# A change to a kernel

A Trainium2 kernel in raw Bass. Each change is traced through the code before it is run; then its result is given, and at the end why.

## The inputs

From the reference program:

~~~python
kernel_name = 'mk_flamingo_gated_d2_seqx_r4_02be8a'
~~~

The reference program's inputs, by name, type and shape:

~~~text
x: float32 [4, 512, 256]
ctx_1024: float32 [4, 64, 256]
g_xattn: float32 [2]
g_ffn: float32 [2]
L0_xattn_Wq: float32 [256, 256]
L0_xattn_Wk: float32 [256, 256]
L0_xattn_Wv: float32 [256, 256]
L0_xattn_Wo: float32 [256, 256]
L0_ffn_gate_w: float32 [8, 256]
L0_ffn_W1: float32 [8, 256, 1024]
L0_ffn_b1: float32 [8, 1024]
L0_ffn_W2: float32 [8, 1024, 256]
L0_ffn_b2: float32 [8, 256]
L0_ffn_sW1: float32 [256, 1024]
L0_ffn_sb1: float32 [1024]
L0_ffn_sW2: float32 [1024, 256]
L0_ffn_sb2: float32 [256]
L1_xattn_Wq: float32 [256, 256]
L1_xattn_bq: float32 [256]
L1_xattn_Wk: float32 [256, 256]
L1_xattn_bk: float32 [256]
L1_xattn_Wv: float32 [256, 256]
L1_xattn_bv: float32 [256]
L1_xattn_ln_gamma: float32 [256]
L1_xattn_ln_beta: float32 [256]
L1_ffn_Wr: float32 [256, 8]
L1_ffn_W1: float32 [8, 256, 1024]
L1_ffn_b1: float32 [8, 1024]
L1_ffn_W2: float32 [8, 1024, 256]
L1_ffn_b2: float32 [8, 256]
~~~

## The kernel

This version passes the check below. Parts that the changes do not touch are left out, as marked.

~~~python
from contextlib import ExitStack
import numpy as np
import concourse.bass as bass
from concourse import mybir
F32 = mybir.dt.float32
F16 = mybir.dt.float16
BF16 = mybir.dt.bfloat16
I32 = mybir.dt.int32
U8 = mybir.dt.uint8
ACT = mybir.ActivationFunctionType
ALU = mybir.AluOpType
AX = mybir.AxisListType.X
P = 128
B, S, D = 4, 512, 256
SC, H, DH = 64, 16, 16
E, F = 8, 1024
T = B * S
TT = T // P
TB = S // P
DC = D // P
FC = F // P
HP = H // 2
SHARED = E
ROUTED = (2 * T + E * (P - 1)) // P
# ... lines 25 to 27 left out
EPS = 1e-5
SLOT = 4 * 2048
SRING = 4
RAW = 2
RAW1 = RAW + 4
def constants():
    p = np.arange(P)
    c = {}
    c["before"] = (p[:, None] < p[None, :]) * 1.0
# ... lines 37 to 43 stand in the diff
    c["full"] = np.broadcast_to(P * np.arange(TT), (P, TT))
# ... lines 45 to 50 stand in the diff
        at += v.shape[1]
# ... lines 52 to 57 stand in the diff
         "L1_xattn_bv", "L1_xattn_ln_gamma", "L1_xattn_ln_beta", "L1_ffn_Wr", "L1_ffn_W1", "L1_ffn_b1",
         "L1_ffn_W2", "L1_ffn_b2"]
def build(nc, a, const, out):
    with ExitStack() as ctx:
        def sb(name, shape, dt):
            return ctx.enter_context(nc.sbuf_tensor(name, shape, dt))
        def sem(name):
            return ctx.enter_context(nc.semaphore(name))
        def dram(name, shape, dt):
            return nc.dram_tensor(name, shape, dt, kind="Internal").ap()
# ... lines 68 to 70 left out
        kv_bias_dram = dram("kv_bias_dram", [P, B * D], F32)
        weights = sb("weights", [P, E + 1, SLOT], F16)
# ... lines 73 to 79 stand in the diff
            return const_early[:, at:at + n] if at < EARLY else const_sb[:, at - EARLY:at - EARLY + n]
        ident = cst("ident")
        ident16 = sb("ident16", [P, P], F16)
        before16 = sb("before16", [P, P], BF16)
        ones16 = sb("ones16", [P, P], BF16)
        gates = sb("gates", [P, 6], F32)
        b1_cols = [sb(f"b1_cols{n}", [P, FC, E + 1 - n], F32) for n in range(2)]
        gate_cols = sb("gate_cols", [P, 2, DC, E], F32)
# ... lines 88 to 95 stand in the diff
        pick = [sb(f"pick{k}", [P, TT, E], F32) for k in range(2)]
# ... lines 97 to 102 stand in the diff
        gather_row = sb("gather_row", [P, ROUTED + 1], I32)
        add_row = sb("add_row", [P, ROUTED + 1], I32)
        gather_now = sb("gather_now", [P, 2], I32)
# ... lines 106 to 114 left out
        x_sb = x_arena[:, :].rearrange("p (t d) -> p t d", t=TT)
# ... lines 116 to 122 left out
        work = sb("work", [P, 4096], F32)
        xln = work[:, 0:2048].rearrange("p (k t d) -> p k t d", k=2, t=TB)
        xlnT = work[:, 2048:4096].rearrange("p (k c s) -> p k c s", k=2, c=DC)
# ... lines 126 to 137 left out
        k_pair = row_arena[:, 2088:3112].bitcast(F16).rearrange("p (l c b m) -> p l c b m", l=2, c=DC, b=B)
        v_pair = row_arena[:, 3112:4136].bitcast(F16).rearrange("p (l b d) -> p l b d", l=2, b=B)
# ... lines 140 to 146 stand in the diff
        q_pair = att[:, 6144:7168].bitcast(F16).rearrange("p (l c s) -> p l c s", l=2, c=DC)
        o_pair = [att[:, at:at + 1024].bitcast(F16).rearrange("p (l c s) -> p l c s", l=2, c=DC) for at in (7168, 5120)]
# ... lines 149 to 156 left out
        ctxT = pre[:, 6144:6656].rearrange("p (c s) -> p c s", c=DC)
        bq_wide = pre[:, 7168:7424].rearrange("p (c m) -> p c m", c=DC)
# ... lines 159 to 165 left out
        from_tile = [w[:, 0:TT * (ROUTED + 2)].rearrange("p (t i) -> p t i", t=TT) for w in scratch]
        tile_hot = [w[:, 704:704 + TT * (ROUTED + 1)].bitcast(F16).rearrange("p (k t i) -> p k t i", k=2, t=TT) for w in scratch]
        row_hot = [w[:, 1408:1408 + TT * P].bitcast(F16).rearrange("p (k t r) -> p k t r", k=2, t=TT) for w in scratch]
        late = row_arena[:, :]
        kvm = late[:, 0:2048].rearrange("p (b c e) -> p b c e", b=B, c=DC)
# ... lines 171 to 182 stand in the diff
        in_const, in_ctx, in_w, in_w1, in_few, in_bias, in_sb2 = (sem(n) for n in ("in_const", "in_ctx", "in_w", "in_w1", "in_few", "in_bias", "in_sb2"))
        in_x = [sem(f"in_x{b}") for b in range(B)]
        in_raw = [sem(f"in_raw{k}") for k in range(RAW + 12)]
        padded = sem("padded")
        pad_ready = sem("pad_ready")
        consts_ready = sem("consts_ready")
        g_ready = sem("g_ready")
        var_ready, rstd_ready = sem("var_ready"), sem("rstd_ready")
        dve_step = sem("dve_step")
        pe_setup, dve_setup, act_setup = sem("pe_setup"), sem("dve_setup"), sem("act_setup")
        kv_stored = sem("kv_stored")
        ln_done, tp_done, xlnT_ready, xlnT_used = sem("ln_done"), sem("tp_done"), sem("xlnT_ready"), sem("xlnT_used")
        x_hi, x_pair_ready = sem("x_hi"), sem("x_pair_ready")
        q_done, q_hi, q_ready = sem("q_done"), sem("q_hi"), sem("q_ready")
# ... lines 197 to 203 stand in the diff
        late_in = sem("late_in")
        logits_done = sem("logits_done")
        diff_ready, sig_ready = sem("diff_ready"), sem("sig_ready")
        picked_ready, count_done, routed = sem("picked_ready"), sem("count_done"), sem("routed")
        rows_hi, rows_lo = sem("rows_hi"), sem("rows_lo")
        x_stored = [[sem(f"x_stored{n}_{b}") for b in range(B)] for n in range(2)]
        s_turned, s_xT_ready, s_up_done, s_gelu_done = sem("s_turned"), sem("s_xT_ready"), sem("s_up_done"), sem("s_gelu_done")
# ... lines 211 to 217 stand in the diff
        out_stored = sem("out_stored")
        def per_layer(name):
            return [sem(f"{name}_{n}") for n in range(2)]
# ... lines 221 to 235 left out
        def split_to(n, u, low):
            e, m, half = unit(n, u)
            if m == 0:
                at = 2048 * low + 1024 * half
                return weights[:, e, at:at + 1024].rearrange("p (g d) -> p g d", d=D)
            at = 4096 + 2048 * half
# ... lines 242 to 244 left out
        AHEAD = 8
        PLACE = 12
# ... lines 247 to 251 left out
        def raw_at(n, u):
# ... lines 253 to 255 left out
            e, at = (PLACE // 4 - 1 + (k - RAW) // 4, (k - RAW) % 4) if n == 0 else (SHARED, k - RAW - AHEAD)
# ... lines 257 to 282 left out
        def tile_loop(eng, n, body):
            assert ROUTED % 2 == 1
            last = body(0, 0, 0, None)
            body(1, 0, 1, last)
            with eng.Fori(0, (ROUTED - 3) // 2) as t:
                last = body(2 * t + 2, t + 1, 0, None)
# ... lines 289 to 297 left out
        ATTENTION_SPLITS = 4 * 4
        def attention_splits(b):
            at = [ATTENTION_SPLITS * i // (2 * B) for i in range(2 * B + 1)]
            return range(at[2 * b], at[2 * b + 1]), range(at[2 * b + 1], at[2 * b + 2])
        def attention1_splits(b):
            first, count = RAW1, unit_count[1] - RAW1
# ... lines 304 to 310 left out
        x_rows = a["x"].rearrange("b s d -> (b s) d")
        def batch_of(rows, b):
# ... lines 313 to 319 stand in the diff
                sp.dma_start(w_in[:, w, :, :], attend0_src(w).rearrange("(c p) i -> p c i", p=P)).then_inc(ready, 16)
            def load_x(b):
                sp.dma_start(x_sb[:, TB * b:TB * b + TB, :], batch_of(x_rows, b)).then_inc(in_x[b], 16)
# ... lines 323 to 329 left out
            sp.dma_start(gate_cols[:, 1, :, :], a["L1_ffn_Wr"].rearrange("(c p) e -> p c e", p=P)).then_inc(in_few, 16)
# ... lines 331 to 334 left out
            sp.dma_start(gates[:, 0:2], a["g_xattn"].partition_broadcast(P)).then_inc(in_bias, 16)
            sp.dma_start(gates[:, 2:4], a["g_ffn"].partition_broadcast(P)).then_inc(in_bias, 16)
            load_x(2)
            load_x(3)
            for w in range(4, 7):
# ... lines 340 to 346 stand in the diff
                    split_done(sp, 0, unit_count[0] - 1)
                elif n == 1 and u < RAW1:
                    sp.wait_ge(s_down_done, B * FC)
# ... lines 350 to 352 left out
                if e == SHARED:
                    src = (a["L0_ffn_sW1"], a["L0_ffn_sW2"])[m]
                else:
                    src = a[f"L{n}_ffn_W{m + 1}"][e, :, :]
                if m == 0:
                    sp.dma_start(raw_at(n, u).rearrange("p g d -> p (g d)"), src[half * P:half * P + P, :]).then_inc(in_raw[raw_no(n, u)], 16)
                else:
# ... lines 360 to 367 stand in the diff
                load_unit(0, u)
# ... lines 369 to 375 left out
            def store_rows(n):
                sp.wait_ge(words_ready, n + 1)
# ... lines 378 to 386 left out
            def load_ahead():
# ... lines 388 to 390 left out
                sp.dma_start(kvm.rearrange("p b c e -> p (b c e)"), kv_dram).then_inc(late_in, 16)
# ... lines 392 to 397 stand in the diff
            for u in range(26, 28):
# ... lines 399 to 420 left out
        def _(pool):
# ... lines 422 to 424 left out
            nc.gpsimd.memset(minus_half[:, :], -0.5).then_inc(consts_ready, 1)
            pool.wait_ge(consts_ready, 4)
# ... lines 427 to 433 stand in the diff
                hi = rows_out[:, TB * b:TB * b + TB, 0:D]
                nc.gpsimd.tensor_tensor(rows_out[:, TB * b:TB * b + TB, D:2 * D], xln[:, s % 2, :, :], hi, ALU.subtract).then_inc(rows_lo, 1)
            def shared_low(m):
                pool.wait_ge(s_hi_done, m + 1)
                nc.gpsimd.tensor_tensor(s_pair[:, m % SRING, 1, :], s_hid[:, m % 2, :], s_pair[:, m % SRING, 0, :], ALU.subtract).then_inc(s_lo_done, 1)
            def ffn_rows(n):
# ... lines 440 to 454 left out
                def add(j, k):
# ... lines 456 to 474 left out
                pool.wait_ge(row_in[1][n], 16 * ((ROUTED + 1) // 2))
            def split(n, u):
                pool.wait_ge(scaled, sum(by_pool(n, v) for v in range(u + 1)))
                nc.gpsimd.tensor_tensor(split_to(n, u, 1), raw_at(n, u), split_to(n, u, 0), ALU.subtract).then_inc(split_lo[1], 1)
            def probs_low(n):
# ... lines 480 to 508 stand in the diff
            expert_at = [pe.alloc_register(f"expert_at{k}") for k in range(2)]
            w1_at = [[[BlockAddress(f"w1_at{f}_{c}_{l}", 2048 * l + 1024 * c + P * f, P, True) for l in range(2)]
                      for c in range(DC)] for f in range(FC)]
            w2_at = [BlockAddress(f"w2_at{f}", 4096 + 2 * D * f, 2 * D, False) for f in range(FC)]
            pe.wait_ge(in_const, 32)
# ... lines 514 to 517 left out
            m.then_inc(pe_setup, 1)
            def weight_turned(i, w):
                for c in range(DC):
                    for o in range(DC):
                        m = nc.tensor.transpose(bank[i][:, c * D + o * P:c * D + o * P + P], w_in[:, w, o, c * P:c * P + P], ident)
                return m
            pe.wait_ge(in_w, 16 * 4)
# ... lines 525 to 530 stand in the diff
                for f in range(FC):
                    at = 128 * n + f * ne
                    nc.tensor.transpose(bank[7][:, at:at + ne], b1_rows[n][0:ne, f * P:f * P + P], ident[0:ne, 0:ne])
            for c in range(DC):
# ... lines 535 to 568 stand in the diff
                return nc.tensor.matmul(out, lhs[1], rhs[0], start=False, stop=last)
# ... lines 570 to 578 left out
            def project(b):
                pe.wait_ge(o_ready, DC * (b + 1))
                for t in range(TB):
# ... lines 582 to 584 left out
                    for c in range(DC):
# ... lines 586 to 592 stand in the diff
                    pe.wait_ge(o_ready, DC * b)
                for o in range(DC):
                    for c in range(DC):
# ... lines 596 to 603 stand in the diff
                        pe.wait_ge(prob_hi, n - 1)
                    c, g = h // 4, 32 * (h % 4)
# ... lines 606 to 616 stand in the diff
                for t in range(TB):
# ... lines 618 to 629 left out
            def second_keys(step):
                if step == 0:
                    for w in range(2):
                        for t in range(2):
                            for c in range(DC):
# ... lines 635 to 641 stand in the diff
                            m = nc.tensor.matmul(s_ps[b % 2][:, (b // 2 * DC + c) * P:(b // 2 * DC + c) * P + P], kv1[r, 0, b // 2, c * P:c * P + P],
# ... lines 643 to 649 stand in the diff
                                at = c * D + e * P
# ... lines 651 to 663 stand in the diff
                m = nc.tensor.matmul(counts, before16[:, :], picked16[:, :, :].rearrange("p t e -> p (t e)"), start=True, stop=False)
# ... lines 665 to 669 left out
            def row_table(n):
                pe.wait_ge(hot_ready, n + 1)
# ... lines 672 to 697 left out
            def shared_down(m):
                b, f = m // FC, m % FC
                pe.wait_ge(s_lo_done, m + 1)
                at = 4096 + 2 * D * f
# ... lines 702 to 734 left out
            def ffn(n):
# ... lines 736 to 802 left out
                down(ROUTED - 1, (ROUTED - 1) % 2, lambda f: None)
            pe.wait_ge(in_w1, 16 * 3)
# ... lines 805 to 828 stand in the diff
            ffn(1)
        @block.scalar
        def _(act):
            act.wait_ge(in_bias, 64)
            nc.scalar.activation(gates[:, 0:4], gates[:, 0:4], ACT.Tanh).then_inc(g_ready, 1)
            act.wait_ge(pe_setup, 2)
            for i in range(2):
                m = nc.scalar.activation(wT[:, i, :, :].rearrange("p c o -> p (c o)"), bank[1 + i][:, :], ACT.Copy)
            m.then_inc(act_setup, 1)
# ... lines 838 to 850 left out
            def rows(s):
                b = s % B
                act.wait_ge(ln_done, s + 1)
                if s >= 8:
                    act.wait_ge(x_updated, 2 * TT)
                nc.scalar.activation(rows_out[:, TB * b:TB * b + TB, 0:D], xln[:, s % 2, :, :], ACT.Copy).then_inc(rows_hi, 1)
            def turn_logits(n, b, rows_too):
                s = 8 * n + 4 + b
                if b > 1:
                    act.wait_ge(xlnT_used, 4 * n + b - 1)
                if b or n == 0:
# ... lines 862 to 875 stand in the diff
                    if n >= 2:
                        act.wait_ge(prob_lo[h % 2], n // 2)
                    nc.scalar.activation(probs[:, n % 2, :], s_ps[h % 2][:, :], ACT.Sigmoid, scale=float(DH) ** -0.5).then_inc(prob_done, 1)
# ... lines 879 to 886 stand in the diff
                for c in range(DC):
# ... lines 888 to 890 left out
                    nc.scalar.activation(o_pair[b % 2][:, 0, c, :], q_ps[c][:, :], ACT.Copy).then_inc(o_hi, 1)
                for u in late_:
# ... lines 893 to 899 stand in the diff
            m.then_inc(act_setup, 1)
            turn_logits(0, 1, False)
            turn_logits(0, 2, True)
            turn_logits(0, 3, True)
            act.wait_ge(pe_setup, 9)
            for b in range(B):
                m = nc.scalar.activation(kvm_out[:, b * 512:b * 512 + 512], bank[2 + b][:, :], ACT.Copy)
            m.then_inc(act_setup, 1)
# ... lines 908 to 966 left out
        def _(dve):
            V = nc.vector
            chain, norms = [0], [0]
            def link(ins):
                chain[0] += 1
                ins.then_inc(dve_step, 1)
                dve.wait_ge(dve_step, chain[0])
            dve.wait_ge(in_const, 32)
            dve.wait_ge(consts_ready, 4)
            V.tensor_copy(row16[:, :], cst("row"))
            V.tensor_copy(ident16[:, :], ident).then_inc(pad_ready, 1)
            link(V.tensor_copy(before16[:, :], cst("before")))
            dve.wait_ge(pe_setup, 1)
            ctx_ps = bank[6][:, :].rearrange("p (c s) -> p c s", c=DC)
            V.tensor_copy(ctxT[:, :, :], ctx_ps).then_inc(dve_setup, 1)
# ... lines 982 to 984 left out
            m.then_inc(dve_setup, 1)
            def weight_pairs():
                dve.wait_ge(act_setup, 2)
                for pair, i in ((wq_pair, 0), (wo_pair, 3)):
# ... lines 989 to 1003 stand in the diff
                        m = V.tensor_scalar(k_pair[:, 0, c, :, SC * j:SC * j + SC], kT[:, c, :, :], cst("kmask")[:, j:j + 1], None, ALU.mult)
                link(m)
                for c in range(DC):
                    for j in range(2):
                        m = V.scalar_tensor_tensor(k_pair[:, 1, c, :, SC * j:SC * j + SC], kT[:, c, :, :], cst("kmask")[:, j:j + 1],
                                                   k_pair[:, 0, c, :, SC * j:SC * j + SC], ALU.mult, ALU.subtract)
                m.then_inc(dve_setup, 1)
            def head_values():
                dve.wait_ge(pe_setup, 5)
# ... lines 1013 to 1017 left out
            def second_keys(step):
# ... lines 1019 to 1025 left out
                elif step == 1:
                    dve.wait_ge(pe_setup, 8)
                    for b in range(B):
                        for c in range(DC):
                            at = (b // 2 * DC + c) * P
                            m = V.tensor_tensor(kv_block[:, b, c, :], s_ps[b % 2][:, at:at + P], cst("kvmask"), ALU.mult)
                    m.then_inc(dve_setup, 1)
                else:
                    dve.wait_ge(pe_setup, 10)
                    V.tensor_copy(kvb_out[:, 0:512], q_ps[0][:, :])
                    V.tensor_copy(kvb_out[:, 512:1024], q_ps[1][:, :]).then_inc(dve_setup, 1)
# ... lines 1037 to 1065 stand in the diff
                    m = V.tensor_tensor(x_pair[:, s, 1, c, :], turn_ps(s)[c][:, :], x_pair[:, s, 0, c, :], ALU.subtract)
                m.then_inc(x_pair_ready, 1)
            def add_attention0(b):
                for t in range(TB):
                    n = TB * b + t
                    dve.wait_ge(proj_done, n + 1)
                    V.scalar_tensor_tensor(x_sb[:, n, :], p_ps[n % 2][:, 0:D], gates[:, 5:6], x_sb[:, n, :], ALU.mult, ALU.add).then_inc(x_updated, 1)
                dve.wait_ge(x_updated, TB * b + TB)
            def attention0(b):
                for c in range(DC):
# ... lines 1076 to 1090 stand in the diff
                    dve.wait_ge(o_hi, DC * b + c + 1)
                    V.tensor_tensor(o_pair[b % 2][:, 1, c, :], q_ps[c][:, :], o_pair[b % 2][:, 0, c, :], ALU.subtract).then_inc(o_ready, 1)
                    if c == 0 and b:
                        add_attention0(b - 1)
            def wide(ap, n):
                return ap.unsqueeze(2).broadcast_to([P, TT, n])
            def pick_experts(n):
                dve.wait_ge(xlnT_used, 4 * (n + 1))
                V.tensor_copy(lg[:, :, :].rearrange("p t e -> p (t e)"), p_ps[0][:, 0:TT * E]).then_inc(logits_done, 1)
# ... lines 1100 to 1111 left out
            def place_rows(n):
# ... lines 1113 to 1125 left out
                link(V.tensor_scalar(base_row[:, :], base_row[:, :], float(P), None, ALU.mult))
                link(V.tensor_tensor(r_a[:, :, :], r_a[:, :, :], base_row[:, :].unsqueeze(1).broadcast_to([P, TT, E]), ALU.add))
                for k in range(2):
# ... lines 1129 to 1142 stand in the diff
                    past = lg[:, 0:m, :]
                    link(V.tensor_tensor(past, cst("tile")[:, first:first + m].unsqueeze(2).broadcast_to([P, m, E]),
# ... lines 1145 to 1148 left out
            def row_tokens(n):
                dve.wait_ge(table_done, n + 1)
# ... lines 1151 to 1180 left out
            def ffn(n):
# ... lines 1182 to 1221 left out
                        result(j - 1, q - (0 if k else 1), 1 - k)
                turned(0, 0)
# ... lines 1224 to 1255 stand in the diff
            row_words_of(0)
            for u in shared_splits(0, FC):
# ... lines 1258 to 1266 left out
            shared_result(2)
            for u in shared_splits(3 * FC, 4 * FC):
# ... lines 1269 to 1304 stand in the diff
            row_tokens(1)
            ffn(1)
def kernel(**inputs):
# ... lines 1308 to 1315 left out
    const = nc.dram_tensor("in_const", CONST.shape, F32, kind="ExternalInput").ap()
# ... lines 1317 to 1320 left out
~~~

## The check

Each version is built for the chip and then run in the instruction-level simulator with its race detector on. The run must end, and the outputs must be finite and agree with the reference within bounds. A version can fail by a data race, a semaphore race, a deadlock, NaN or inf, wrong values, a read of memory that it has not written, or a refusal by the build. The simulator fills memory that was never written with NaN and refuses most reads of bytes that still belong to an earlier tile.

## Change 1, to the kernel above

~~~diff
--- before.py
+++ after.py
@@ -37,7 +37,7 @@
     c["vmask"] = ((np.arange(D)[None, :] // DH) % 2 == (p[:, None] // SC)) * 1.0
     c["kvmask"] = (p[:, None] // DH == p[None, :] // DH) * (float(DH) ** -0.5)
     c["kmask"] = ((p[:, None] // DH) % 2 == np.arange(2)[None, :]) * 1.0
-    c["row"] = np.broadcast_to(np.arange(P) - P, (P, P))
+    c["row"] = np.broadcast_to(np.arange(P), (P, P))
     c["ident"] = np.eye(P)
     c["rev"] = np.broadcast_to(E - np.arange(E), (P, E))
     c["upto"] = np.broadcast_to((np.arange(E)[None, :] <= np.arange(E)[:, None]).reshape(-1), (P, E * E))
@@ -45,6 +45,7 @@
     c["tile"] = np.broadcast_to(np.arange(ROUTED + 2), (P, ROUTED + 2))
     c["token"] = 1 + p[:, None] + P * np.arange(TT)[None, :]
     c["trash"] = 1 + T + p[:, None]
+    c["ones"] = np.ones((P, P))
     at, where = 0, {}
     for k, v in c.items():
         where[k] = (at, v.shape[1])
@@ -52,6 +53,7 @@
     return np.concatenate(list(c.values()), axis=1).astype(np.float32), where
 CONST, WHERE = constants()
 EARLY = WHERE["ident"][0]
+LATE = WHERE["ones"][0]
 NAMES = ["x", "ctx_1024", "g_xattn", "g_ffn", "L0_xattn_Wq", "L0_xattn_Wk", "L0_xattn_Wv", "L0_xattn_Wo",
          "L0_ffn_gate_w", "L0_ffn_W1", "L0_ffn_b1", "L0_ffn_W2", "L0_ffn_b2", "L0_ffn_sW1", "L0_ffn_sb1",
          "L0_ffn_sW2", "L0_ffn_sb2", "L1_xattn_Wq", "L1_xattn_bq", "L1_xattn_Wk", "L1_xattn_bk", "L1_xattn_Wv",
@@ -73,7 +75,7 @@
         weights_at = nc.sbuf_base - 2 * (E + 1) * SLOT
         weight_bytes = weights[:, :, :].rearrange("p e w -> p (e w)").bitcast(U8)
         raw = sb("raw", [P, RAW, 1024], F32)
-        const_sb = sb("const_sb", [P, CONST.shape[1] - EARLY], F32)
+        const_sb = sb("const_sb", [P, LATE - EARLY], F32)
         const_early = weights[:, 4:6, :].rearrange("p e w -> p (e w)").bitcast(F32)[:, 7424:7424 + EARLY]
         def cst(name):
             at, n = WHERE[name]
@@ -88,8 +90,8 @@
         padding_row = sb("padding_row", [P, 2 * D], F16)
         sb2_row = padding_row[:, 0:2 * D].bitcast(F32)
         ln_stats = sb("ln_stats", [P, TB, 6], F32)
-        ln_mv = sb("ln_mv", [P, TB, 2], F32)
-        ln_rstd = sb("ln_rstd", [P, TB], F32)
+        ln_mv = sb("ln_mv", [P, 2, TB, 2], F32)
+        ln_rstd = sb("ln_rstd", [P, 2, TB], F32)
         minus_half = sb("minus_half", [P, TB], F32)
         lg = sb("lg", [P, TT, E], F32)
         r_a = sb("r_a", [P, TT, E], F32)
@@ -97,6 +99,9 @@
         picked16 = sb("picked16", [P, TT + 1, E], BF16)
         top = [sb(f"top{k}", [P, TT], F32) for k in range(2)]
         order = [sb(f"order{k}", [P, TT], F32) for k in range(2)]
+        r_b = r_a[:, :, :].rearrange("p t e -> p (t e)")
+        place_i, row_i = (r_b[:, at:at + 2 * TT].bitcast(I32).rearrange("p (k t) -> p k t", k=2) for at in (0, 2 * TT))
+        row_at, tile_at = (r_b[:, at:at + TT].bitcast(F16).rearrange("p (k t) -> p k t", k=2) for at in (4 * TT, 5 * TT))
         gate_w = [sb(f"gate_w{k}", [P, TT], F32) for k in range(2)]
         place = [sb(f"place{k}", [P, TT], F32) for k in range(2)]
         row16 = sb("row16", [P, P], F16)
@@ -140,7 +145,7 @@
         x_pair = work[:, :].bitcast(F16).rearrange("p (b l c s) -> p b l c s", b=B, l=2, c=DC)
         att = weights[:, 6:8, :].rearrange("p e w -> p (e w)").bitcast(F32)
         prob_pair = att[:, 0:4096].bitcast(F16).rearrange("p (h l s) -> p h l s", h=HP, l=2)
-        xln0 = att[:, 0:2048].rearrange("p (k t d) -> p k t d", k=2, t=TB)
+        xln0 = work[:, 2048:4096].rearrange("p (k t d) -> p k t d", k=2, t=TB)
         wq_pair = att[:, 4096:4608].bitcast(F16).rearrange("p (l c o) -> p l c o", l=2, c=DC)
         wo_pair = att[:, 4608:5120].bitcast(F16).rearrange("p (l c o) -> p l c o", l=2, c=DC)
         wT = att[:, 5120:6144].rearrange("p (w c o) -> p w c o", w=2, c=DC)
@@ -171,12 +176,15 @@
         kvb = late[:, 2048:3072].rearrange("p (b d) -> p b d", b=B)
         gamma = late[:, 3072:3328]
         beta = late[:, 3328:3584]
+        ones_row = late[0:1, 3584:3584 + P]
         bank = [ctx.enter_context(nc.psum_tensor(f"bank{i}", [P, 512], F32)) for i in range(8)]
         tp_ps, q_ps, s_ps, p_ps = bank[0:2], bank[2:4], bank[4:6], bank[6:8]
         xT_ps = [bank[k][:, 0:256].bitcast(F16) for k in range(2)]
         h_ps = [bank[2:4], bank[4:6]]
         def turn_ps(s):
-            return s_ps if s in (0, 2) else tp_ps
+            return s_ps if s == 0 else tp_ps
+        def normed(s):
+            return xln0[:, s, :, :] if s < 2 else xln[:, s % 2, :, :]
         y_ps = bank[6:8]
         s_h_ps, s_y_ps = bank[0:2], bank[2:6]
         s_xT_ps = bank[6][:, :].bitcast(F16).rearrange("p (c r) -> p c r", c=2 * DC)
@@ -197,7 +205,7 @@
         score_done, prob_done, prob_hi = sem("score_done"), sem("prob_done"), sem("prob_hi")
         prob_lo = [sem(f"prob_lo{k}") for k in range(2)]
         o_done, o_hi, o_ready = sem("o_done"), sem("o_hi"), sem("o_ready")
-        attended = sem("attended")
+        attended, beta_ready, beta_added = sem("attended"), sem("beta_ready"), sem("beta_added")
         proj_done, x_updated = sem("proj_done"), sem("x_updated")
         split_hi, scaled = sem("split_hi"), sem("scaled")
         split_lo = [sem(f"split_lo{k}") for k in range(2)]
@@ -211,7 +219,7 @@
         s_hi_done, s_down_done = sem("s_hi_done"), sem("s_down_done")
         s_lo_done = sem("s_lo_done")
         s_biased, s_added = sem("s_biased"), sem("s_added")
-        words_ready, hot_ready, table_done = sem("words_ready"), sem("hot_ready"), sem("table_done")
+        words_ready, hot_ready, table_done = (sem(n) for n in ("words_ready", "hot_ready", "table_done"))
         rows_stored = [sem(f"rows_stored{n}") for n in range(2)]
         b2_in = [sem(f"b2_in{n}") for n in range(2)]
         x_back = [sem(f"x_back{b}") for b in range(B)]
@@ -313,7 +321,7 @@
             return rows[b * S:(b + 1) * S, :].rearrange("(t p) d -> p t d", p=P)
         @block.sync
         def _(sp):
-            sp.dma_start(const_sb[:, :], const[:, EARLY:]).then_inc(in_const, 16)
+            sp.dma_start(const_sb[:, :], const[:, EARLY:LATE]).then_inc(in_const, 16)
             sp.dma_start(const_early, const[:, 0:EARLY]).then_inc(in_const, 16)
             sp.dma_start(ctx_in[:, :, :], a["ctx_1024"].rearrange("b s d -> (b s) d").rearrange("(t p) d -> p t d", p=P)).then_inc(in_ctx, 16)
             def load_w(w, ready):
@@ -340,7 +348,7 @@
                 load_w(w, in_w1)
             def load_unit(n, u):
                 if n == 0 and 4 <= u < AHEAD:
-                    sp.wait_ge(pe_setup, 3)
+                    sp.wait_ge(pe_setup, 4)
                 if n == 0 and u >= AHEAD + RAW:
                     split_done(sp, 0, u - RAW)
                 if n == 1 and u < RAW:
@@ -360,8 +368,8 @@
                     sp.dma_start(raw_at(n, u), src[half * F // 2:(half + 1) * F // 2, :].rearrange("(f p) d -> p f d", p=P))\
                       .then_inc(in_raw[raw_no(n, u)], 16)
             def store_kv():
-                sp.wait_ge(act_setup, 4)
-                sp.wait_ge(dve_setup, 9)
+                sp.wait_ge(act_setup, 5)
+                sp.wait_ge(dve_setup, 8)
                 sp.dma_start(kv_dram, kvm_out).then_inc(kv_stored, 16)
                 sp.dma_start(kv_bias_dram, kvb_out).then_inc(kv_stored, 16)
             for u in range(AHEAD + RAW):
@@ -392,6 +400,7 @@
                 sp.dma_start(kvb.rearrange("p b d -> p (b d)"), kv_bias_dram).then_inc(late_in, 16)
                 sp.dma_start(gamma, a["L1_xattn_ln_gamma"].partition_broadcast(P)).then_inc(late_in, 16)
                 sp.dma_start(beta, a["L1_xattn_ln_beta"].partition_broadcast(P)).then_inc(late_in, 16)
+                sp.dma_start(ones_row, const[0:1, LATE:LATE + P]).then_inc(late_in, 16)
                 for u in range(RAW1):
                     load_unit(1, u)
             store_rows(0)
@@ -427,7 +436,7 @@
             def reciprocal_roots(first, count):
                 for i in range(first, first + count):
                     pool.wait_ge(var_ready, i + 1)
-                    nc.gpsimd.tensor_tensor(ln_rstd[:, :], ln_rstd[:, :], minus_half[:, :], ALU.pow).then_inc(rstd_ready, 1)
+                    nc.gpsimd.tensor_tensor(ln_rstd[:, i % 2, :], ln_rstd[:, i % 2, :], minus_half[:, :], ALU.pow).then_inc(rstd_ready, 1)
             def rows(s):
                 b = s % B
                 pool.wait_ge(rows_hi, s // 8 * B + b + 1)
@@ -480,29 +489,37 @@
                 pool.wait_ge(prob_hi, n + 1)
                 h = n % HP
                 nc.gpsimd.tensor_tensor(prob_pair[:, h, 1, :], probs[:, n % 2, :], prob_pair[:, h, 0, :], ALU.subtract).then_inc(prob_lo[1], 1)
-            reciprocal_roots(0, B)
+            reciprocal_roots(0, 2)
             for b in range(B):
+                reciprocal_roots(b + 2, 1)
                 for h in range(1, HP, 2):
                     probs_low(HP * b + h)
                 if b >= 2:
-                    reciprocal_roots(b + 2, 1)
                     rows(b + 2)
-            for s in range(6, 8):
-                reciprocal_roots(s, 1)
-                rows(s)
+            reciprocal_roots(6, 2)
+            rows(6)
+            rows(7)
             for m in range(B * FC):
                 shared_low(m)
             ffn_rows(0)
+            pool.wait_ge(beta_ready, 1)
+            roots = 2 * B
+            reciprocal_roots(roots, 2)
             for b in range(B):
-                reciprocal_roots(2 * B + 2 * b, 2)
+                pool.wait_ge(ln_done, 9 + b)
+                nc.gpsimd.tensor_tensor(x_sb[:, TB * b:TB * b + TB, :], x_sb[:, TB * b:TB * b + TB, :],
+                                        beta.unsqueeze(1).broadcast_to([P, TB, D]), ALU.add).then_inc(beta_added, 1)
+                reciprocal_roots(roots + 2 + 2 * b if b < 2 else roots + 4 + b, 1)
                 for u in attention1_splits(b):
                     if by_pool(1, u):
                         split(1, u)
-            reciprocal_roots(4 * B, 1)
+                if b < 2:
+                    reciprocal_roots(roots + 3 + 2 * b, 1)
+            reciprocal_roots(4 * B, 2)
             for s in range(12, 16):
                 rows(s)
-                if s < 15:
-                    reciprocal_roots(s + B + 1, 1)
+                if s < 14:
+                    reciprocal_roots(s + 6, 1)
             ffn_rows(1)
         @block.tensor
         def _(pe):
@@ -525,6 +542,23 @@
             for w in range(4):
                 m = weight_turned(w, w)
             m.then_inc(pe_setup, 1)
+            def transposed(s):
+                pe.wait_ge(ln_done, s + 1)
+                if 2 <= s <= 4:
+                    pe.wait_ge(x_pair_ready, s)
+                elif s > 4:
+                    pe.wait_ge(xlnT_ready, s - 4)
+                for c in range(DC):
+                    for t in range(TB):
+                        m = nc.tensor.transpose(turn_ps(s)[c][:, t * P:t * P + P], normed(s)[:, t, c * P:c * P + P], ident)
+                m.then_inc(tp_done, 1)
+            transposed(0)
+            pe.wait_ge(act_setup, 1)
+            pe.wait_ge(dve_setup, 1)
+            for o in range(DC):
+                for c in range(DC):
+                    m = nc.tensor.matmul(bank[1][:, o * D:o * D + D], wT[:, 0, c, o * P:o * P + P], ctxT[:, c, :], start=c == 0, stop=c == DC - 1)
+            m.then_inc(pe_setup, 1)
             pe.wait_ge(in_few, 16 * 6)
             for n in range(2):
                 ne = E + 1 - n
@@ -535,34 +569,12 @@
                 m = nc.tensor.transpose(bank[7][:, 256 + c * E:256 + c * E + E], gate_rows[:, c * P:c * P + P], ident[0:E, 0:E])
             m = nc.tensor.transpose(bank[7][:, 256 + DC * E:256 + DC * E + DC], bq_rows, ident[0:DC, 0:DC])
             m.then_inc(pe_setup, 1)
-            def transposed(s):
-                pe.wait_ge(ln_done, s + 1)
-                if s == 4:
-                    pe.wait_ge(x_pair_ready, B)
-                elif s > 4:
-                    pe.wait_ge(xlnT_ready, s - 4)
-                src = xln0 if s < B else xln
-                for c in range(DC):
-                    for t in range(TB):
-                        m = nc.tensor.transpose(turn_ps(s)[c][:, t * P:t * P + P], src[:, s % 2, t, c * P:c * P + P], ident)
-                m.then_inc(tp_done, 1)
-            transposed(0)
-            pe.wait_ge(act_setup, 1)
-            pe.wait_ge(dve_setup, 1)
-            for o in range(DC):
-                for c in range(DC):
-                    m = nc.tensor.matmul(bank[1][:, o * D:o * D + D], wT[:, 0, c, o * P:o * P + P], ctxT[:, c, :], start=c == 0, stop=c == DC - 1)
-            m.then_inc(pe_setup, 1)
-            pe.wait_ge(dve_setup, 4)
+            pe.wait_ge(act_setup, 3)
+            pe.wait_ge(dve_setup, 2)
             for b in range(B):
                 for c in range(DC):
                     m = nc.tensor.matmul(bank[6 + b // 2][:, b % 2 * D:b % 2 * D + D], ctxT2[:, c, b, :], wT[:, 1, c, :], start=c == 0, stop=c == DC - 1)
             m.then_inc(pe_setup, 1)
-            pe.wait_ge(dve_setup, 5)
-            transposed(1)
-            for s in range(2, B):
-                pe.wait_ge(x_pair_ready, s - 1)
-                transposed(s)
             def product_of_pairs(out, lhs, rhs, first, last):
                 nc.tensor.matmul(out, lhs[0], rhs[0], start=first, stop=False)
                 nc.tensor.matmul(out, lhs[0], rhs[1], start=False, stop=False)
@@ -586,7 +598,7 @@
                         m = product_of_pairs(p_ps[n % 2][:, 0:D], [o_pair[b % 2][:, l, c, t * P:t * P + P] for l in range(2)],
                                              [wo_pair[:, l, c, :] for l in range(2)], c == 0, c == DC - 1)
                     m.then_inc(proj_done, 1)
-            pe.wait_ge(dve_setup, 6)
+            pe.wait_ge(dve_setup, 3)
             for b in range(B):
                 pe.wait_ge(x_pair_ready, b + 1)
                 if b:
@@ -596,8 +608,10 @@
                         m = product_of_pairs(q_ps[o][:, :], [wq_pair[:, l, c, o * P:o * P + P] for l in range(2)],
                                              [x_pair[:, b, l, c, :] for l in range(2)], c == 0, c == DC - 1)
                 m.then_inc(q_done, 1)
+                if b == 0:
+                    pe.wait_ge(dve_setup, 4)
+                transposed(b + 1)
                 pe.wait_ge(q_ready, b + 1)
-                pe.wait_ge(x_pair_ready, B - 1)
                 for h in range(HP):
                     n = HP * b + h
                     if n >= 2:
@@ -606,11 +620,12 @@
                     m = product_of_pairs(s_ps[h % 2][:, :], [k_pair[g:g + 32, l, c, b, :] for l in range(2)],
                                          [q_pair[g:g + 32, l, c, :] for l in range(2)], True, True)
                     m.then_inc(score_done, 1)
+                if b == 0:
+                    pe.wait_ge(dve_setup, 5)
                 values(b, 0)
                 if b:
                     project(b - 1)
                 values(b, 1)
-            transposed(4)
             project(B - 1)
             def logits(n, s):
                 pe.wait_ge(xlnT_ready, s - 3)
@@ -635,7 +650,7 @@
                                 m = nc.tensor.matmul(q_ps[w][:, t * D:t * D + D], ctxT[:, c, t * P:t * P + P], wT1[:, w, c, :], start=c == 0, stop=c == DC - 1)
                     m.then_inc(pe_setup, 1)
                 elif step == 1:
-                    pe.wait_ge(dve_setup, 7)
+                    pe.wait_ge(dve_setup, 6)
                     for b in range(B):
                         r = slice(SC * (b % 2), SC * (b % 2) + SC)
                         for c in range(DC):
@@ -643,7 +658,7 @@
                                                  kv1[r, 1, b // 2, c * P:c * P + P], start=True, stop=True)
                     m.then_inc(pe_setup, 1)
                 elif step == 2:
-                    pe.wait_ge(dve_setup, 8)
+                    pe.wait_ge(dve_setup, 7)
                     for b in range(B):
                         for c in range(DC):
                             for e in range(DC):
@@ -651,13 +666,13 @@
                                 m = nc.tensor.matmul(bank[2 + b][:, at:at + P], w_in[:, 4, e, c * P:c * P + P], kv_block[:, b, e, :], start=True, stop=True)
                     m.then_inc(pe_setup, 1)
                 else:
-                    pe.wait_ge(act_setup, 4)
+                    pe.wait_ge(act_setup, 5)
                     for b in range(B):
                         for e in range(DC):
                             at = b % 2 * D + e * P
                             m = nc.tensor.matmul(q_ps[b // 2][:, at:at + P], bq_wide[:, e, :], kv_block[:, b, e, :], start=True, stop=True)
                     m.then_inc(pe_setup, 1)
-                    pe.wait_ge(dve_setup, 9)
+                    pe.wait_ge(dve_setup, 8)
             def router_counts(n):
                 pe.wait_ge(picked_ready, n + 1)
                 counts = p_ps[1][:, 0:(TT + 1) * E]
@@ -805,24 +820,26 @@
             for w in range(2):
                 m = weight_turned(4 + w, 5 + w)
             m.then_inc(pe_setup, 1)
-            pe.wait_ge(act_setup, 3)
+            pe.wait_ge(act_setup, 4)
             router_logits(0, second_keys)
             shared_expert()
             ffn(0)
-            pe.wait_ge(late_in, 64)
+            pe.wait_ge(late_in, 80)
             pe.wait_ge(y_read[0], ROUTED)
             transposed(8)
             for b in range(B):
                 s = 8 + b
+                transposed(s + 1)
                 pe.wait_ge(xlnT_ready, s - 3)
                 for t in range(TB):
                     i = TB * b + t
                     if i >= 2:
                         pe.wait_ge(attended, i - 1)
+                    o = p_ps[i % 2][:, 0:D]
+                    nc.tensor.matmul(o, ones_row, kvb[0:1, b, :], start=True, stop=False)
                     for c in range(DC):
-                        m = nc.tensor.matmul(p_ps[i % 2][:, 0:D], xlnT[:, s % 2, c, t * P:t * P + P], kvm[:, b, c, :], start=c == 0, stop=c == DC - 1)
+                        m = nc.tensor.matmul(o, xlnT[:, s % 2, c, t * P:t * P + P], kvm[:, b, c, :], start=False, stop=c == DC - 1)
                     m.then_inc(proj_done, 1)
-                transposed(s + 1)
             router_logits(1, lambda b: None)
             router_counts(1)
             row_table(1)
@@ -862,14 +879,25 @@
                     read_out(s)
                 if rows_too:
                     rows(s)
-            for s in range(B):
+            def x_high(s):
                 act.wait_ge(tp_done, s + 1)
                 for c in range(DC):
                     nc.scalar.activation(x_pair[:, s, 0, c, :], turn_ps(s)[c][:, :], ACT.Copy).then_inc(x_hi, 1)
+            x_high(0)
+            act.wait_ge(pe_setup, 4)
+            for n in range(2):
+                ne = E + 1 - n
+                nc.scalar.activation(b1_cols[n][:, :, :].rearrange("p f e -> p (f e)"), bank[7][:, 128 * n:128 * n + FC * ne], ACT.Copy)
+            nc.scalar.activation(bq_wide[:, :, :], bank[7][:, 256 + DC * E:256 + DC * E + DC].unsqueeze(2).broadcast_to([P, DC, P]), ACT.Copy)
+            nc.scalar.activation(gate_cols[:, 0, :, :].rearrange("p c e -> p (c e)"), bank[7][:, 256:256 + DC * E], ACT.Copy).then_inc(act_setup, 1)
             for b in range(B):
                 act.wait_ge(q_done, b + 1)
                 for c in range(DC):
                     nc.scalar.activation(q_pair[:, 0, c, :], q_ps[c][:, :], ACT.Copy, scale=1.0 / W_SCALE).then_inc(q_hi, 1)
+                if b < B - 1:
+                    x_high(b + 1)
+                else:
+                    turn_logits(0, 0, False)
                 for h in range(HP):
                     n = HP * b + h
                     act.wait_ge(score_done, n + 1)
@@ -879,8 +907,6 @@
                     if b and h % 4 == 0:
                         act.wait_ge(o_done, DC * (b - 1) + h // 4 + 1)
                     nc.scalar.activation(prob_pair[:, h, 0, :], s_ps[h % 2][:, :], ACT.Sigmoid, scale=float(DH) ** -0.5).then_inc(prob_hi, 1)
-                if b == 0:
-                    act.wait_ge(pe_setup, 3)
                 early, late_ = attention_splits(b)
                 for u in early:
                     split(0, u)
@@ -893,7 +919,6 @@
                     split(0, u)
                 if b >= 2:
                     rows(b + 2)
-            turn_logits(0, 0, False)
             act.wait_ge(pe_setup, 6)
             for w in range(2):
                 m = nc.scalar.activation(wT1[:, w, :, :].rearrange("p c o -> p (c o)"), s_ps[w][:, :], ACT.Copy)
@@ -989,15 +1014,8 @@
                     m = V.scalar_tensor_tensor(pair[:, 1, :, :].rearrange("p c o -> p (c o)"), bank[i][:, :], W_SCALE,
                                                pair[:, 0, :, :].rearrange("p c o -> p (c o)"), ALU.mult, ALU.subtract)
                 m.then_inc(dve_setup, 1)
-            def biases_by_feature():
+            def keys():
                 dve.wait_ge(pe_setup, 3)
-                for n in range(2):
-                    ne = E + 1 - n
-                    V.tensor_copy(b1_cols[n][:, :, :].rearrange("p f e -> p (f e)"), bank[7][:, 128 * n:128 * n + FC * ne])
-                V.tensor_copy(bq_wide[:, :, :], bank[7][:, 256 + DC * E:256 + DC * E + DC].unsqueeze(2).broadcast_to([P, DC, P]))
-                V.tensor_copy(gate_cols[:, 0, :, :].rearrange("p c e -> p (c e)"), bank[7][:, 256:256 + DC * E]).then_inc(dve_setup, 1)
-            def keys():
-                dve.wait_ge(pe_setup, 4)
                 kT = bank[1][:, :].rearrange("p (c b s) -> p c b s", c=DC, b=B)
                 for c in range(DC):
                     for j in range(2):
@@ -1037,29 +1055,39 @@
             def split(n, u):
                 dve.wait_ge(split_hi, unit_no(n, u) + 1)
                 V.scalar_tensor_tensor(split_to(n, u, 1), raw_at(n, u), W_SCALE, split_to(n, u, 0), ALU.mult, ALU.subtract).then_inc(split_lo[0], 1)
-            def normalise(src, dst):
+            def moments(src):
+                k = norms[0] % 2
+                norms[0] += 1
                 for t in range(TB):
                     m = V.bn_stats(ln_stats[:, t, :], src[:, t, :])
                 link(m)
                 for t in range(TB):
-                    m = V.bn_aggr(ln_mv[:, t, :], ln_stats[:, t, :])
+                    m = V.bn_aggr(ln_mv[:, k, t, :], ln_stats[:, t, :])
                 link(m)
-                V.tensor_scalar(ln_rstd[:, :], ln_mv[:, :, 1], EPS, None, ALU.add).then_inc(var_ready, 1)
-                norms[0] += 1
-                dve.wait_ge(rstd_ready, norms[0])
+                V.tensor_scalar(ln_rstd[:, k, :], ln_mv[:, k, :, 1], EPS, None, ALU.add).then_inc(var_ready, 1)
+                return norms[0]
+            def normalise(src, dst, number):
+                k = (number - 1) % 2
+                dve.wait_ge(rstd_ready, number)
                 for t in range(TB):
-                    m = V.tensor_scalar(dst[:, t, :], src[:, t, :], ln_mv[:, t, 0:1], ln_rstd[:, t:t + 1], ALU.subtract, ALU.mult)
+                    m = V.tensor_scalar(dst[:, t, :], src[:, t, :], ln_mv[:, k, t, 0:1], ln_rstd[:, k, t:t + 1], ALU.subtract, ALU.mult)
                 return m
             def batch(b):
                 return x_sb[:, TB * b:TB * b + TB, :]
-            def layer_norm(s):
-                if s in (4, 5):
-                    dve.wait_ge(q_done, s - 3)
-                elif s >= 2:
+            def norm_begin(s):
+                if s < B:
+                    dve.wait_ge(in_x[s], 16)
+                return moments(batch(s % B))
+            def norm_end(s, number):
+                if s in (2, 3):
+                    dve.wait_ge(q_done, s - 1)
+                elif s >= 4:
                     dve.wait_ge(tp_done, s - 1)
                 if s % 8 >= 6:
                     dve.wait_ge(rows_lo, s // 8 * B + s % 8 - 5)
-                normalise(batch(s % B), (xln0 if s < B else xln)[:, s % 2, :, :]).then_inc(ln_done, 1)
+                normalise(batch(s % B), normed(s), number).then_inc(ln_done, 1)
+            def layer_norm(s):
+                norm_end(s, norm_begin(s))
             def x_low(s):
                 for c in range(DC):
                     dve.wait_ge(x_hi, DC * s + c + 1)
@@ -1076,15 +1104,17 @@
                     dve.wait_ge(q_hi, DC * b + c + 1)
                     m = V.scalar_tensor_tensor(q_pair[:, 1, c, :], q_ps[c][:, :], 1.0 / W_SCALE, q_pair[:, 0, c, :], ALU.mult, ALU.subtract)
                 m.then_inc(q_ready, 1)
+                number = norm_begin(b + 2)
                 for h in range(0, HP, 2):
                     n = HP * b + h
                     dve.wait_ge(prob_hi, n + 1)
                     V.tensor_tensor(prob_pair[:, h, 1, :], probs[:, n % 2, :], prob_pair[:, h, 0, :], ALU.subtract).then_inc(prob_lo[0], 1)
+                    if h == 2 and b < B - 1:
+                        x_low(b + 1)
+                norm_end(b + 2, number)
                 if b:
                     for u in attention_splits(b - 1)[1]:
                         split(0, u)
-                if b >= 2:
-                    layer_norm(b + 2)
                 for u in attention_splits(b)[0]:
                     split(0, u)
                 for c in range(DC):
@@ -1129,14 +1159,16 @@
                     link(V.tensor_tensor(lg[:, :, :], pick[k][:, :, :], r_a[:, :, :], ALU.mult))
                     link(V.reduce_sum(place[k][:, :], lg[:, :, :], AX))
                 for k in range(2):
-                    tiles_of = from_tile[n][:, :, :]
-                    link(V.tensor_scalar(top[1][:, :], place[k][:, :], 1.0 / P, None, ALU.mult))
-                    link(V.tensor_tensor(tiles_of, wide(top[1][:, :], ROUTED + 2), cst("tile").unsqueeze(1).broadcast_to([P, TT, ROUTED + 2]), ALU.is_ge))
-                    link(V.reduce_sum(top[1][:, :], tiles_of, AX))
-                    link(V.scalar_tensor_tensor(place[k][:, :], top[1][:, :], -float(P), place[k][:, :], ALU.mult, ALU.add))
-                    link(V.tensor_tensor(tiles_of[:, :, 0:ROUTED + 1], tiles_of[:, :, 0:ROUTED + 1], tiles_of[:, :, 1:ROUTED + 2], ALU.subtract))
-                    link(V.tensor_tensor(tile_hot[n][:, k, :, :], tiles_of[:, :, 0:ROUTED + 1], wide(cst("token"), ROUTED + 1), ALU.mult))
-                    m = V.tensor_tensor(row_hot[n][:, k, :, :], row16[:, :].unsqueeze(1).broadcast_to([P, TT, P]), wide(place[k][:, :], P), ALU.is_equal)
+                    link(V.tensor_copy(place_i[:, k, :], place[k][:, :]))
+                link(V.tensor_scalar(row_i[:, :, :], place_i[:, :, :], P - 1, None, ALU.bitwise_and))
+                link(V.tensor_copy(row_at[:, :, :], row_i[:, :, :]))
+                link(V.tensor_scalar(row_i[:, :, :], place_i[:, :, :], P.bit_length() - 1, None, ALU.arith_shift_right))
+                link(V.tensor_copy(tile_at[:, :, :], row_i[:, :, :]))
+                for k in range(2):
+                    link(V.tensor_tensor(from_tile[n][:, :, 0:ROUTED + 1], cst("tile")[:, 0:ROUTED + 1].unsqueeze(1).broadcast_to([P, TT, ROUTED + 1]),
+                                         wide(tile_at[:, k, :], ROUTED + 1), ALU.is_equal))
+                    link(V.tensor_tensor(tile_hot[n][:, k, :, :], from_tile[n][:, :, 0:ROUTED + 1], wide(cst("token"), ROUTED + 1), ALU.mult))
+                    m = V.tensor_tensor(row_hot[n][:, k, :, :], row16[:, :].unsqueeze(1).broadcast_to([P, TT, P]), wide(row_at[:, k, :], P), ALU.is_equal)
                 m.then_inc(hot_ready, 1)
                 for first in range(0, ROUTED, TT):
                     m = min(TT, ROUTED - first)
@@ -1224,32 +1256,27 @@
                 pick_weight(0, 0)
                 tile_loop(dve, n, body)
                 result(ROUTED - 1, (ROUTED - 1) // 2, (ROUTED - 1) % 2)
-            def first_norm(b):
-                dve.wait_ge(in_x[b], 16)
-                layer_norm(b)
-            first_norm(0)
+            first = norm_begin(0)
             weight_pairs()
-            biases_by_feature()
-            first_norm(1)
+            norm_end(0, first)
+            second = norm_begin(1)
             x_low(0)
             keys()
+            norm_end(1, second)
             head_values()
-            first_norm(2)
-            x_low(1)
-            first_norm(3)
-            x_low(2)
-            x_low(3)
             dve.wait_ge(g_ready, 1)
             link(V.tensor_scalar(gates[:, 4:5], gates[:, 2:3], 1.0 / W_SCALE, None, ALU.mult))
             link(V.tensor_scalar(gates[:, 5:6], gates[:, 0:1], 1.0 / W_SCALE, None, ALU.mult))
             for b in range(B):
                 attention0(b)
+            third = norm_begin(6)
             add_attention0(B - 1)
-            layer_norm(6)
+            last = norm_begin(7)
+            norm_end(6, third)
             second_keys(0)
             for u in attention_splits(B - 1)[1]:
                 split(0, u)
-            layer_norm(7)
+            norm_end(7, last)
             second_keys(1)
             pick_experts(0)
             second_keys(2)
@@ -1269,36 +1296,45 @@
                 split(0, u)
             shared_result(3)
             ffn(0)
-            dve.wait_ge(late_in, 64)
+            dve.wait_ge(late_in, 80)
             link(V.tensor_scalar(gamma, gamma, gates[:, 1:2], None, ALU.mult))
-            link(V.tensor_scalar(beta, beta, gates[:, 1:2], None, ALU.mult))
-            def add_attention1(b):
-                s = 8 + b
-                dve.wait_ge(tp_done, s + 1)
-                u = xln[:, s % 2, :, :]
-                link(V.tensor_tensor(u, u, kvb[:, b, :].unsqueeze(1).broadcast_to([P, TB, D]), ALU.add))
+            V.tensor_scalar(beta, beta, gates[:, 1:2], None, ALU.mult).then_inc(beta_ready, 1)
+            def sums1(b):
+                u = normed(8 + b)
+                dve.wait_ge(tp_done, 9 + b)
                 for t in range(TB):
                     i = TB * b + t
                     dve.wait_ge(proj_done, TT + i + 1)
-                    m = V.tensor_tensor(u[:, t, :], p_ps[i % 2][:, 0:D], u[:, t, :], ALU.add)
-                    m.then_inc(attended, 1)
+                    V.tensor_tensor(u[:, t, :], p_ps[i % 2][:, 0:D], u[:, t, :], ALU.add).then_inc(attended, 1)
                 dve.wait_ge(attended, TB * (b + 1))
-                link(normalise(u, u))
+                return moments(u)
+            def add_attention1(b, number):
+                u = normed(8 + b)
+                link(normalise(u, u, number))
                 link(V.tensor_tensor(u, u, gamma.unsqueeze(1).broadcast_to([P, TB, D]), ALU.mult))
-                link(V.tensor_tensor(u, u, beta.unsqueeze(1).broadcast_to([P, TB, D]), ALU.add))
+                dve.wait_ge(beta_added, b + 1)
                 V.tensor_tensor(batch(b), batch(b), u, ALU.add).then_inc(x_updated, TB)
                 dve.wait_ge(x_updated, TT + TB * (b + 1))
+            def second_norm(b):
+                dve.wait_ge(x_back[b], 16)
+                layer_norm(8 + b)
             for u in range(RAW1):
                 split(1, u)
+            second_norm(0)
+            second_norm(1)
             for b in range(B):
-                dve.wait_ge(x_back[b], 16)
-                layer_norm(8 + b)
-                add_attention1(b)
+                number = sums1(b)
                 for u in attention1_splits(b):
                     if not by_pool(1, u):
                         split(1, u)
+                add_attention1(b, number)
+                if b < 2:
+                    second_norm(b + 2)
+            numbers = [norm_begin(12), norm_begin(13)]
             for s in range(12, 16):
-                layer_norm(s)
+                norm_end(s, numbers[s - 12])
+                if s < 14:
+                    numbers.append(norm_begin(s + 2))
             pick_experts(1)
             row_words_of(1)
             place_rows(1)
~~~

### Trace

1. The diff, in order.
 - Constants: `row` becomes 0..127. `ones` is appended last, and `LATE` is its offset.
 - Buffers: `const_sb` ends at `LATE`. `ln_mv` and `ln_rstd` are doubled. `place_i`, `row_i`, `row_at` and `tile_at` are carved from `r_a`. `xln0` moves to `work[:, 2048:4096]`. `ones_row` sits at `late[0:1, 3584:3712]`.
 - `turn_ps` uses banks 4 and 5 only for s = 0. `normed(s)` is added, as are semaphores `beta_ready` and `beta_added`.
 - SP: `pe_setup` 4, `act_setup` 5, `dve_setup` 8, and a fifth `late_in` DMA.
 - Pool: new root order, and the beta add into `x_sb`.
 - PE: keys go before biases, `transposed(b + 1)` moves into the attention loop, and setup counts are renumbered. In layer 1 `transposed(s + 1)` goes ahead of the projection, with a K=1 bias matmul.
 - ACT: takes the bias copies, and interleaves `x_high(b + 1)` and `turn_logits(0, 0)`.
 - DVE: norms are split into begin and end, `place_rows` goes through integers, and layer 1 is split into `sums1` and `add_attention1`.

2. Setup counts. PE increments `pe_setup`: ctx 1, weights 2, keys 3, biases 4, values 5. DVE `keys` waits for 3, ACT for 4, and `head_values` for 5. With the bias copies gone, DVE has `weight_pairs` 3, `keys` 4, `head_values` 5, then 6, 7 and 8. The PE waits 3, 4, 5, 6, 7 and 8 match. ACT has wT 1, a hidden 2 (which `weight_pairs` waits for), biases 3, wT1 4, kvm 5. The waits 3, 4 and 5 match. Bank 7 is rewritten by the values matmuls after `pe.wait_ge(act_setup, 3)`. The counts agree.

3. Does the moved `xln0` collide with `x_pair`? Each `x_pair` batch is 1024 floats. `normed(0)` is 2048..3071 (the bytes of batch 2) and `normed(1)` is 3072..4095 (batch 3). `x_high(2)` waits for `tp_done` 3 and `x_high(3)` for 4, so PE has read both. `normed(2)` covers batch 0, and `norm_end(2)` waits for `q_done` 1. `normed(3)` covers batch 1 and waits for `q_done` 2. `norm_end(4)` waits for `tp_done` 3. `xlnT` slot 0 lies over batch 2, and ACT reaches `turn_logits(0, 0)` after `q_done` 4. All closed by those waits.

4. Turn banks. `transposed(1)` writes banks 0 and 1 after `pe.wait_ge(dve_setup, 4)`, so the pair and key reads are over. For s = 2..4 `x_pair_ready` ≥ s says the preceding batch was read out. Scores of b = 0 reuse banks 4 and 5 after `x_pair_ready` 1. Closed.

5. Attention progress, b = 0. PE: q, `transposed(1)` (`ln_done` 2, from `norm_end(1)`), then scores. ACT: q_hi, `x_high(1)`, probabilities. DVE: q low, `norm_begin(2)`, `x_low(1)` at h = 2, `norm_end(2)`. Pool serves var 3 before its probabilities. At b = 3 `transposed(4)` needs `ln_done` 5, given by `norm_end(4)` in `attention0(2)`, and `x_pair_ready` 4 from the same call. No cycle here.

6. Norm numbering and double buffers. Layer 0 uses numbers 1..8 alternately. `norm_begin(7)` runs before `norm_end(6)`, but they hold slots 1 and 0. Layer 1 takes 9 and 10, then sums 11, norm 12, sums 13, norm 14, sums 15, sums 16. Pool's roots 8, 9, 10, 11, 12, 13, 14, 15 cover them in order. Closed.

7. `place_rows`. `r_a` is 128 floats and the views end at 96. Their first write follows the linked `reduce_sum`. Old rows were r−128 against a table of −128..−1; new rows are r against 0..127. Tile equality gives the same one-hot as the old step difference. ROUTED = 39, so the slice of 40 fits within 41. The Trainium skill's page on DVE scalar operands says bitwise operations and shifts pass raw bits, which suits int32 views. Values are unchanged.

8. Bias matmul. `ones_row` is filled by the DMA counted in `late_in` 80 = 5·16, which PE awaits. `bq_wide` is broadcast along m, so every row of `kvb` is equal and row 0 suffices. The bank opens with `start=True` and the rest use `start=False`. Closed.

9. Layer 1 order on PE. The printed loop is `for b in range(B)`: `s = 8 + b`, `transposed(s + 1)`, then the wait on `xlnT_ready`, then the matmuls that increment `proj_done`. `transposed(s)` begins with `pe.wait_ge(ln_done, s + 1)`. Is each `ln_done` given without that trip's projection?
 - b = 0: `transposed(9)` needs 10. DVE runs `second_norm(0)` and `second_norm(1)` first, giving 9 and 10. It passes.
 - b = 1: `transposed(10)` needs 11. `second_norm(2)` ends DVE's trip 0, which needs only `proj_done` 17..20 from PE's trip 0. It passes.
 - b = 2: `transposed(11)` needs 12. `second_norm(3)` ends DVE's trip 1, on PE's trip 1. It passes.
 - b = 3: `transposed(12)` needs 13.

10. Who gives `ln_done` 13? Its only increment is in `norm_end`, and s = 0..11 give 12. The thirteenth is `norm_end(12, ...)`, printed after DVE's `for b in range(B)` has ended. DVE's trip 3 has no `second_norm` (`if b < 2`). That trip starts with `sums1(3)`, which waits `proj_done` ≥ TT + i + 1 for i = 12..15, that is 29..32. PE issues those four matmul groups after `transposed(12)` in its trip 3. After trip 2 `proj_done` stands at 28.

11. Does anything break the cycle? PE holds at `ln_done` ≥ 13 with 12, on its own in-order stream. DVE holds at `proj_done` ≥ 29 with 28. No other printed line increments either past that point: `project` supplied 16 in layer 0. Pool after trip 3 waits for var 16, which `sums1(3)` would give. Before the change `transposed(s + 1)` followed the projection, so `proj_done` 32 came first. Now both engines stand still on every schedule.

12. Other layer 1 accesses. Pool's beta add to batch b waits for `ln_done` 9 + b, after DVE's read of that batch, and DVE's add waits for `beta_added`. ACT's layer 1 read-out lines are left out, but none can supply `ln_done`, whose norm is on DVE.

13. Weighing. The rearranged setup, buffers and integer placement close by their waits. The circle at b = 3 in layer 1 does not depend on timing: `transposed(12)` precedes the projection that its own input needs. The forecast is a hang near the end of the second attention.

Verdict before the run: it deadlocks (chance of passing: 3 in 100).

### Result

The version deadlocked.

~~~text
DeadlockException: Deadlock detected!
simulate(): machine quiescent with 33 timeline(s) still parked — deadlock:
  core 0 I-262: parked on SemWait { wait: SyncWait { sync_type: semaphore, id: 161, ant_name: Some("split_lo1"), wait_mode: sem_ge_imm, wait_value: Some(10), wait_reg: None }, receive_overhead_ns: 0 }
  core 0 I-2750: parked on SemWait { wait: SyncWait { sync_type: semaphore, id: 136, ant_name: Some("ln_done"), wait_mode: sem_ge_imm, wait_value: Some(13), wait_reg: None }, receive_overhead_ns: 12 }
  core 0 I-4448: parked on SemWait { wait: SyncWait { sync_type: semaphore, id: 112, ant_name: Some("in_raw1"), wait_mode: sem_ge_imm, wait_value: Some(320), wait_reg: None }, receive_overhead_ns: 8 }
  core 0 I-5797: parked on SemWait { wait: SyncWait { sync_type: semaphore, id: 156, ant_name: Some("proj_done"), wait_mode: sem_ge_imm, wait_value: Some(29), wait_reg: None }, receive_overhead_ns: 7 }
[cut]
~~~

## Trying a fix

Steps 9 to 11 already found this circle. I-2750 is PE's `ln_done` wait for 13 inside `transposed(12)`, and I-5797 is DVE's `proj_done` wait for 29 in `sums1(3)`. A repair keeps three early turns and puts `transposed(12)` behind the last projection. The message is cut.

~~~diff
--- before.py
+++ after.py
@@ -830,5 +830,6 @@
             for b in range(B):
                 s = 8 + b
-                transposed(s + 1)
+                if b < B - 1:
+                    transposed(s + 1)
                 pe.wait_ge(xlnT_ready, s - 3)
                 for t in range(TB):
@@ -841,4 +842,5 @@
                         m = nc.tensor.matmul(o, xlnT[:, s % 2, c, t * P:t * P + P], kvm[:, b, c, :], start=False, stop=c == DC - 1)
                     m.then_inc(proj_done, 1)
+            transposed(8 + B)
             router_logits(1, lambda b: None)
             router_counts(1)
~~~

PE now issues the groups that bring `proj_done` to 32 before it asks for `ln_done` 13, so DVE can leave `sums1(3)` and reach `norm_end(12)`. The count of turns stays the same, and `transposed(12)` still precedes `router_logits(1)`, where it stood before the change. The risk lies in what the hang hid: the bytes under `ones_row`, ACT's left-out waits and the second placement through integers. The printed counts of these parts close, so a pass is likely. Chance of passing: 80 in 100.

The patched version passed the check.

The run confirms the cause: the counts that both engines awaited are now reached and the layer completes. The patch cures the fault and keeps the three early turns. Another place to mend, not tried here, would be DVE's order, with `norm_end(12, ...)` ahead of `sums1(3)` and Pool's roots renumbered to suit. The patched version was not run on a chip.

## Why change 1 failed

The rule comes from the code: a wait holds every later instruction of its stream. Before the change the projection stood ahead of `transposed(s + 1)`, and that order protected the last trip. The waits cannot be satisfied, which the Trainium skill's page on debugging hangs lists as a cause, so a chip would hang too (not run).

The trace in hindsight. The forecast was right, by the real cause. Step 10 and the two opposed waits in step 11 decided it.

One sentence of step 11 is false: "Pool after trip 3 waits for var 16". That wait is inside trip 3: `roots + 4 + b` is 15 there, so `pool.wait_ge(var_ready, i + 1)` asks for 16 before that trip's splits.

Step 12 touched left-out scalar lines, but the verdict did not need them. The patched version keeps the rest of the rearrangement, so the closures in steps 2 to 8 stand for the simulator; the chip is not settled by that.

To carry over. When an instruction that waits is moved ahead of work that another engine awaits, follow every trip of the loop, the last one too. The increment that the moved instruction awaits must not stand, in the other engine's stream, behind a wait for the work that now comes later.
